# A change to a kernel

A Trainium2 kernel in raw Bass. Each change is traced through the code before it is run; then its result is given, and at the end why.

## The inputs

From the reference program:

~~~python
kernel_name = 'mk_adj_preln_d4_adj_256_f06fb8'
~~~

The reference program's inputs, by name, type and shape:

~~~text
x: float32 [64, 256, 256]
adj: int32 [64, 256, 256]
L0_gnn_Wqkv: float32 [768, 256]
L0_gnn_bqkv: float32 [768]
L0_gnn_Wo: float32 [256, 256]
L0_gnn_bo: float32 [256]
L0_gnn_ln1_g: float32 [256]
L0_gnn_ln1_b: float32 [256]
L0_gnn_W1: float32 [1024, 256]
L0_gnn_b1: float32 [1024]
L0_gnn_W2: float32 [256, 1024]
L0_gnn_b2: float32 [256]
L0_gnn_ln2_g: float32 [256]
L0_gnn_ln2_b: float32 [256]
L1_gnn_W_msg: float32 [256, 256]
L1_gnn_W_upd: float32 [256, 256]
L1_gnn_bias: float32 [256]
L2_gnn_W: float32 [4, 256, 64]
L2_gnn_a_src: float32 [4, 5, 64]
L2_gnn_a_dst: float32 [4, 5, 64]
L2_gnn_bias: float32 [4, 64]
L2_gnn_ln_gamma: float32 [4, 64]
L2_gnn_ln_beta: float32 [4, 64]
L3_gnn_Wq: float32 [256, 256]
L3_gnn_Wk: float32 [256, 256]
L3_gnn_Wv: float32 [256, 256]
L3_gnn_Wo: float32 [256, 256]
L3_gnn_bo: float32 [256]
~~~

## The kernel

This version passes the check below. Parts that the changes do not touch are left out, as marked.

~~~python
from contextlib import ExitStack
import numpy as np
import concourse.bass as bass
from concourse import mybir
ALU = mybir.AluOpType
ACT = mybir.ActivationFunctionType
AX = mybir.AxisListType
F32 = mybir.dt.float32
BF16 = mybir.dt.bfloat16
I32 = mybir.dt.int32
P = 128
N = 256
D = 256
NT = N // P
KT = D // P
HEADS, HD = 8, 32
H2, HO = 4, 64
TYPES = 5
FF = 1024
FT = FF // P
EC = 2 * H2 * TYPES
ES = H2 * TYPES
HUGE = 3.0e38
MASKED = -float(2 ** 100)
SLOPE = 0.01
EPS_PRE, EPS_L2 = 1e-5, 1e-6
QSCALE = float(np.float32(1.0 / np.sqrt(HD)))
GROUP = 4
EVEN = 0.25 * N * N
OTHERS = 3 + H2 * (7 * TYPES + 2 * (TYPES - 1))
ROWS = ["bv", "bo0", "ln1_g", "ln1_b", "b2", "ln2_g", "ln2_b", "l1_bias", "l2_g", "l2_b", "bo3"]
COLS = {"bq": (0, 2), "bk": (2, 2), "ln1_g": (4, 2), "ln1_b": (6, 2), "b1": (8, FT), "l2_bias": (8 + FT, 2)}
NCOLS = 10 + FT
LN_NO = {("A", "pre"): 0, ("B", "post1"): 0, ("B", "post2"): 1, ("B", "pre"): 2, ("C", "pre"): 0, ("D", "pre"): 0}
HEADS_IN_ORDER = {"A": (0, 1, 2, 3, 4, 5, 6, 7), "C": (0, 1, 2, 3), "D": (2, 3, 0, 1, 6, 7, 4, 5)}
NO = {s: {h: k for k, h in enumerate(HEADS_IN_ORDER[s])} for s in "ACD"}
def eight(s):
    h = HEADS_IN_ORDER[s]
    return (("scores", 0), ("top", h[0]), ("top", h[1]), ("exp", h[0]), ("exp", h[1]), ("scores", 1), ("top", h[2]), ("top", h[3]),
            ("turn", h[0]), ("move", h[0]), ("exp", h[2]), ("turn", h[1]), ("move", h[1]), ("exp", h[3]), ("scores", 2), ("top", h[4]), ("top", h[5]),
            ("turn", h[2]), ("move", h[2]), ("exp", h[4]), ("turn", h[3]), ("move", h[3]), ("exp", h[5]),
            ("recip", 0), ("weigh", 0), ("spread", 0), ("normal", 0),
            ("scores", 3), ("top", h[6]), ("top", h[7]), ("turn", h[4]), ("move", h[4]), ("exp", h[6]), ("turn", h[5]), ("move", h[5]), ("exp", h[7]),
            ("turn", h[6]), ("move", h[6]), ("turn", h[7]), ("move", h[7]), ("recip", 1), ("weigh", 1), ("spread", 1), ("normal", 1))
FOUR = (("scores", 0), ("more", 0), ("slope", 0), ("top", 0), ("slope", 1), ("exp", 0), ("top", 1), ("exp", 1),
# ... lines 46 to 48 left out
STEPS = {
# ... lines 50 to 60 left out
LAG = {"A": 0, "B": 2, "C": 3, "D": 4}
FIRST_STEP = {"A": 0, "B": 23, "C": 28, "D": 16}
UNROLLED = 4
TURNS = ("ADDABDAADDDACBCDACBCDDABADDBDDDBDACDBACDDAADBACCACDACADDBDCAACBDDCDDBDDADCBADCAADDAABACCCDDCADBBACAC"
         "ADADADCBADBABCDAACCDAABBCABCADCCCADBAACCDAAAADCABCBCBDACABACCCDBACDAADDCDBCCCDAADA")
LN = {"ln_stats": 2, "ln_aggr": 2, "ln_var": 1, "ln_rstd": 1, "ln_z": 2, "zT_psum": 1, "hT_ready": 1}
HEADS_OF_8 = {"v_psum": 1, "v_ready": 1, "q_psum": 1, "k_psum": 1, "s_psum": 8, "negmax": 16, "probs": 16, "pT_psum": 8, "pT_ready": 8,
              "rinv": 2, "rwide": 2, "pv_done": 2, "rT_psum": 2, "rT_ready": 2, "ctxT_ready": 2, "wo_psum": 1}
PER_GRAPH = {
# ... lines 70 to 80 left out
def build(nc, x, adj, wqkv0, wo0, w1, w2, wl1, wl2, w2t, ablk, wqkv3, wo3, rows, cols, out):
# ... lines 82 to 86 left out
    with ExitStack() as ctx:
        def sb(name, shape, dt=F32):
            return ctx.enter_context(nc.sbuf_tensor(name, shape, dt))
        def of(stages, name, shape, dt=F32):
            return {s: sb(f"{name}_{s}", shape, dt) for s in stages}
        wqkv_s = {"A": sb("wqkv0_s", [P, KT, 3 * D]), "D": sb("wqkv3_s", [P, KT, 3 * D])}
        wo_s = {"A": sb("wo0_s", [P, KT, D]), "D": sb("wo3_s", [P, KT, D])}
        w1_s = sb("w1_s", [P, KT, FF])
        w2_s = sb("w2_s", [P, FT, D])
        wl1_s = sb("wl1_s", [P, KT, 2 * D])
        wl2_s = sb("wl2_s", [P, KT, D + ES])
        ablk_s = sb("ablk_s", [P, KT, EC])
        wlr_s = sb("wlr_s", [P, KT, H2, HD])
        unit = sb("unit", [P, 3])
        rows_s = sb("rows_s", [P, len(ROWS), D])
        cols_s = sb("cols_s", [P, NCOLS])
        lnb2 = sb("lnb2", [P, D])
        ident = sb("ident", [P, P])
# ... lines 105 to 118 left out
        pr, pT = of("ACD", "pr", [P, GROUP, NT, N]), of("ACD", "pT", [P, GROUP, NT, N])
# ... lines 120 to 129 left out
        esd, other = sb("esd", [P, NT, ES]), sb("other", [P, NT, N], BF16)
        xbias = of("CD", "xbias", [P, NT, D])
        o2 = sb("o2", [P, NT, D])
        hst, hmv = sb("hst", [P, 8, 6]), sb("hmv", [P, 8, 2])
        hvar, hrs = sb("hvar", [P, 8]), sb("hrs", [P, 8])
        xo = sb("xo", [P, NT, D])
        upd = r2
        rwide = ctxT
        ww, uu = pT["C"], pr["C"]
        c2 = rT["C"]
        mtmp = rT["A"]
        dst_rows, part = pT["C"][:, 0, 0], pT["C"][:, 1]
        w2t_s = pT["A"][:, 0]
        bank = {s: [ctx.enter_context(nc.psum_tensor(f"bank_{s}{b}", [P, 2, 256], F32)) for b in range(2)] for s in "ABCD"}
        sems = {s: {n: ctx.enter_context(nc.semaphore(f"{n}_{s}")) for n in PER_GRAPH[s]} for s in "ABCD"}
        weights_loaded = ctx.enter_context(nc.semaphore("weights_loaded"))
        consts_set = ctx.enter_context(nc.semaphore("consts_set"))
        ones_set = ctx.enter_context(nc.semaphore("ones_set"))
        eye_ready = ctx.enter_context(nc.semaphore("eye_ready"))
        wait_carried = ctx.enter_context(nc.semaphore("wait_carried"))
        wa_psum = ctx.enter_context(nc.semaphore("wa_psum"))
        wa_ready = ctx.enter_context(nc.semaphore("wa_ready"))
        def row(name):
            return rows_s[:, ROWS.index(name), :]
        def rowt(name):
            r = ROWS.index(name)
            return rows_s[:, r:r + 1, :].broadcast_to([P, NT, D])
        def col(name, k):
            c = COLS[name][0] + k
            return cols_s[:, c:c + 1]
        def sem(s, name):
            return sems[s][name]
        def nth(s, name, at, k):
            (loop, place), lag = at
            per = PER_GRAPH[s][name]
            return loop * (UNROLLED * per) + (k + (place - lag - 1) * per)
        def past(s, name, at):
            return nth(s, name, at, 0)
        def graph(at):
            (loop, place), lag = at
            return loop * UNROLLED + (place - lag - 1)
        def later(at):
            return not (isinstance(at[0][0], int) and graph(at) < 1)
        def flat(pair):
            return pair[:].rearrange("p a c -> p (a c)")
        def in_turn():
            given = dict.fromkeys("ABCD", 0)
            for s in TURNS:
                k = FIRST_STEP[s] + given[s]
                given[s] += 1
                yield (s, LAG[s], *STEPS[s][k]) if k < len(STEPS[s]) else (s, LAG[s] - 1, *STEPS[s][k - len(STEPS[s])])
            assert all(given[s] == len(STEPS[s]) for s in "ABCD")
        ROUND = list(in_turn())
        LAGS = [step[1] for step in ROUND]
        first = -(-(max(LAGS) + 2) // UNROLLED)
        last = (graphs + min(LAGS) + 1) // UNROLLED
        LOOP = range(first, last)
        OPENING = [(0, i) for i in range(min(LAGS), first * UNROLLED)]
        CLOSING = [(0, i) for i in range(last * UNROLLED, graphs + max(LAGS) + 1)]
        def known(turn):
            return isinstance(turn[0], int)
        def steps_at(turn):
            for s, lag, what, *arg in ROUND:
                if not known(turn) or 0 <= graph((turn, lag)) < graphs:
                    yield s, (turn, lag), what, arg
        block = ctx.enter_context(nc.Block())
        @block.sync
        def _(sp):
            for dst, src in ((wqkv_s["A"], wqkv0), (wo_s["A"], wo0), (w1_s, w1), (w2_s, w2), (wl1_s, wl1),
                             (w2t_s, w2t), (ablk_s, ablk), (wqkv_s["D"], wqkv3), (wo_s["D"], wo3)):
                sp.dma_start(dst[:] if dst is not w2t_s else dst, src.rearrange("(t p) n -> p t n", p=P)).then_inc(weights_loaded, 16)
            sp.dma_start(wl2_s[:, :, 0:D], wl2.rearrange("(t p) n -> p t n", p=P)).then_inc(weights_loaded, 16)
            sp.dma_start(rows_s[:], rows).then_inc(weights_loaded, 16)
            sp.dma_start(cols_s[:], cols).then_inc(weights_loaded, 16)
            def load(s, at):
                if later(at):
                    if s == "A":
                        sp.wait_ge(sem("A", "adjf_ready"), past("A", "adjf_ready", at))
                        sp.sem_inc(wait_carried, 1)
                        sp.wait_ge(sem("A", "ln_z"), past("A", "ln_z", at))
                        sp.sem_inc(wait_carried, 1)
                    if s == "B":
                        sp.wait_ge(sem("B", "adjf_ready"), past("B", "adjf_ready", at))
                        sp.sem_inc(wait_carried, 1)
                        sp.wait_ge(sem("B", "xa_ready"), past("B", "xa_ready", at))
                        sp.sem_inc(wait_carried, 1)
                    if s == "C":
                        sp.wait_ge(sem("C", "beyond_col"), past("C", "beyond_col", at))
                        sp.sem_inc(wait_carried, 1)
                        sp.wait_ge(sem("C", "edges"), past("C", "edges", at))
                        sp.sem_inc(wait_carried, 1)
                    if s == "D":
                        sp.wait_ge(sem("D", "mask_ready"), past("D", "mask_ready", at))
                        sp.sem_inc(wait_carried, 1)
                sp.dma_start(adji[s][:], adj_v[graph(at)]).then_inc(sem(s, "adj_loaded"), 16)
                if s in "AB":
                    sp.dma_start(xin[s][:], x_v[graph(at)]).then_inc(sem(s, "x_loaded"), 16)
            def store(at):
                sp.wait_ge(sem("D", "out_ready"), nth("D", "out_ready", at, 1))
                sp.sem_inc(wait_carried, 1)
                sp.dma_start(out_v[graph(at)], xo[:]).then_inc(sem("D", "out_stored"), 16)
            def go(turn):
                for s in "ABCD":
                    if not known(turn) or 0 <= graph((turn, LAG[s] - 1)) < graphs:
                        load(s, (turn, LAG[s] - 1))
                if not known(turn) or 0 <= graph((turn, LAG["D"])) < graphs:
                    store((turn, LAG["D"]))
            until = (graphs + min(LAG.values()) - 1) // UNROLLED
            for i in range(min(LAGS) - 1, LOOP.start * UNROLLED):
                go((0, i))
            with sp.Fori(LOOP.start, until) as loop:
                for place in range(UNROLLED):
                    go((loop, place))
            for i in range(until * UNROLLED, graphs + max(LAGS) + 1):
                go((0, i))
            sp.wait_ge(sem("D", "out_stored"), 16 * graphs)
        @block.gpsimd
        def _(pool):
            nc.gpsimd.memset(power[:], -0.5).then_inc(consts_set, 1)
            nc.gpsimd.memset(ones[:], 1.0).then_inc(consts_set, 1)
            nc.gpsimd.memset(ident[:], 0.0).then_inc(consts_set, 1)
            nc.gpsimd.memset(identb[:], 0.0).then_inc(consts_set, 1)
            nc.gpsimd.memset(off_diagonal[:], MASKED).then_inc(consts_set, 1)
            pool.wait_ge(consts_set, 5)
            for m in (ident, identb):
                nc.gpsimd.affine_select(out=m[:], in_=m[:], compare_op=ALU.not_equal, fill=1.0, base=0,
                                        pattern=[[-1, P]], channel_multiplier=1).then_inc(eye_ready, 1)
            for t in range(NT):
                nc.gpsimd.affine_select(out=off_diagonal[:, t, :], in_=off_diagonal[:, t, :], compare_op=ALU.not_equal, fill=0.0,
                                        base=t * P, pattern=[[-1, N]], channel_multiplier=1).then_inc(eye_ready, 1)
            pool.wait_ge(weights_loaded, 16 * 12)
            nc.gpsimd.tensor_tensor(lnb2[:], row("ln1_b"), row("b2"), ALU.add).then_inc(eye_ready, 1)
            pool.wait_ge(eye_ready, 5)
            def go(turn):
                for s, at, what, arg in steps_at(turn):
                    if what == "stats":
                        n = LN_NO[s, arg[0]]
                        pool.wait_ge(sem(s, "ln_var"), nth(s, "ln_var", at, n + 1))
                        pool.sem_inc(wait_carried, 1)
                        nc.gpsimd.tensor_tensor(rstd[s][:], var[s][:], power[:, 0:NT], ALU.pow).then_inc(sem(s, "ln_rstd"), 1)
                    if s == "A" and what == "scale":
                        pool.wait_ge(sem("A", "ln_z"), nth("A", "ln_z", at, 2))
                        pool.sem_inc(wait_carried, 1)
                        if later(at):
                            pool.wait_ge(sem("A", "r1_ready"), past("A", "r1_ready", at))
                            pool.sem_inc(wait_carried, 1)
                        nc.gpsimd.tensor_scalar(hb[:], z["A"][:], 0.0, None, ALU.max).then_inc(sem("A", "hb_ready"), 1)
                        pool.wait_ge(sem("A", "hb_ready"), nth("A", "hb_ready", at, 1))
                        pool.sem_inc(wait_carried, 1)
                        nc.gpsimd.tensor_tensor(hb[:], hb[:], rowt("bo0"), ALU.add).then_inc(sem("A", "hb_ready"), 1)
                    if s == "B" and what == "prepare":
                        pool.wait_ge(sem("B", "adj_loaded"), nth("B", "adj_loaded", at, 16))
                        pool.sem_inc(wait_carried, 1)
                        if later(at):
                            pool.wait_ge(sem("B", "msg_psum"), past("B", "msg_psum", at))
                            pool.sem_inc(wait_carried, 1)
                        nc.gpsimd.tensor_copy(adjf["B"][:], adji["B"][:]).then_inc(sem("B", "adjf_ready"), 1)
                        pool.wait_ge(sem("B", "x_loaded"), nth("B", "x_loaded", at, 16))
                        pool.sem_inc(wait_carried, 1)
                        nc.gpsimd.tensor_tensor(xin["B"][:], xin["B"][:], rowt("ln2_b"), ALU.add).then_inc(sem("B", "xplus"), 1)
                    if s == "B" and what == "scale" and arg[0] == "post1":
                        pool.wait_ge(sem("B", "ln_z"), nth("B", "ln_z", at, 2))
                        pool.sem_inc(wait_carried, 1)
                        if later(at):
                            pool.wait_ge(sem("B", "r2_ready"), past("B", "r2_ready", at))
                            pool.sem_inc(wait_carried, 1)
                        nc.gpsimd.tensor_tensor(r1n[:], z["B"][:], rowt("ln1_g"), ALU.mult).then_inc(sem("B", "r1n_ready"), 1)
                        pool.wait_ge(sem("B", "r1n_ready"), nth("B", "r1n_ready", at, 1))
                        pool.sem_inc(wait_carried, 1)
                        nc.gpsimd.tensor_tensor(r1n[:], r1n[:], lnb2[:, None, :].broadcast_to([P, NT, D]), ALU.add)\
                            .then_inc(sem("B", "r1n_ready"), 1)
                    if s == "C" and what == "scale":
                        pool.wait_ge(sem("B", "xb_ready"), nth("B", "xb_ready", at, 2))
                        pool.sem_inc(wait_carried, 1)
                        if later(at):
                            pool.wait_ge(sem("C", "xc_ready"), past("C", "xc_ready", at))
                            pool.sem_inc(wait_carried, 1)
                        nc.gpsimd.tensor_tensor(xbias["C"][:], xb[:], rowt("l2_b"), ALU.add).then_inc(sem("C", "x_bias"), 1)
                    if s == "D" and what == "scale":
                        pool.wait_ge(sem("C", "xc_ready"), nth("C", "xc_ready", at, 8))
                        pool.sem_inc(wait_carried, 1)
                        if later(at):
                            pool.wait_ge(sem("D", "out_ready"), past("D", "out_ready", at))
                            pool.sem_inc(wait_carried, 1)
                        nc.gpsimd.tensor_tensor(xbias["D"][:], xc[:], rowt("bo3"), ALU.add).then_inc(sem("D", "x_bias"), 1)
                    if what == "types_mean":
                        pool.wait_ge(sem("C", "hln_var"), nth("C", "hln_var", at, 1))
                        pool.sem_inc(wait_carried, 1)
                        nc.gpsimd.tensor_tensor(hrs[:], hvar[:], power[:], ALU.pow).then_inc(sem("C", "hln_rstd"), 1)
            for turn in OPENING:
                go(turn)
            with pool.Fori(LOOP.start, LOOP.stop) as loop:
                for place in range(UNROLLED):
                    go((loop, place))
            for turn in CLOSING:
                go(turn)
        @block.scalar
        def _(act):
            act.wait_ge(weights_loaded, 16 * 12)
            act.wait_ge(wa_psum, 1)
            act.wait_ge(consts_set, 5)
            wa = bank["A"][0]
            nc.scalar.activation(wl2_s[:, :, D:D + ES], wa[:, :, 0:ES], ACT.Copy).then_inc(wa_ready, 1)
            act.wait_ge(ones_set, 2)
            nc.scalar.activation(wlr_s[:, :, :, 0], wa[:, :, 0:ES].rearrange("p k (h t) -> p k h t", t=TYPES)[:, :, :, 0], ACT.Copy)\
                .then_inc(wa_ready, 1)
            for k in range(KT):
                nc.scalar.activation(wlr_s[:, k, :, 1:1 + TYPES], wa[:, k, ES:EC].rearrange("p (h t) -> p h t", t=TYPES), ACT.Copy)\
                    .then_inc(wa_ready, 1)
            act.wait_ge(ones_set, 5)
            def go(turn):
                for s, at, what, arg in steps_at(turn):
                    b = bank[s]
                    if s == "A" and what == "prepare":
                        act.wait_ge(sem("A", "adj_loaded"), nth("A", "adj_loaded", at, 16))
                        if later(at):
                            act.wait_ge(sem("A", "mask_step"), past("A", "mask_step", at))
                        nc.scalar.activation(adjf["A"][:], adji["A"][:], ACT.Copy).then_inc(sem("A", "adjf_ready"), 1)
                    if s == "C" and what == "prepare":
                        act.wait_ge(sem("C", "adj_loaded"), nth("C", "adj_loaded", at, 16))
                        if later(at):
                            act.wait_ge(sem("C", "lr_psum"), past("C", "lr_psum", at))
                        nc.scalar.activation(spare[:], adji["C"][:], ACT.Square, bias=power[:, 0:1], accum_out=beyond_col[:])\
                            .then_inc(sem("C", "beyond_col"), 1)
                    if what == "relu" and arg[0] == "post1":
                        act.wait_ge(sem("B", "zT_psum"), nth("B", "zT_psum", at, 1))
                        for k in range(KT):
                            nc.scalar.activation(hT["B"][:, k, :], b[1][:, k, :], ACT.Identity,
                                                 bias=col("ln1_b", k), scale=col("ln1_g", k)).then_inc(sem("B", "hT_ready"), 1)
                    if what == "relu" and arg[0] == "pre":
                        act.wait_ge(sem(s, "zT_psum"), nth(s, "zT_psum", at, 2 if s == "B" else 1))
                        nc.scalar.activation(hT[s][:], b[0 if s == "B" else 1][:], ACT.Relu).then_inc(sem(s, "hT_ready"), 1)
                    if s == "A" and what == "k":
                        act.wait_ge(sem("A", "k_psum"), nth("A", "k_psum", at, 1))
                        for g in range(2):
                            nc.scalar.activation(kT["A"][:, g, :], b[0][:, g, :], ACT.Identity, bias=col("bk", g)).then_inc(sem("A", "k_ready"), 1)
                    if s == "D" and what == "v":
                        act.wait_ge(sem("D", "v_psum"), nth("D", "v_psum", at, 1))
                        nc.scalar.activation(vp["D"][:], b[0][:], ACT.Copy).then_inc(sem("D", "v_ready"), 1)
                    if s == "D" and what == "k":
                        act.wait_ge(sem("D", "k_psum"), nth("D", "k_psum", at, 1))
                        nc.scalar.activation(kT["D"][:], b[0][:], ACT.Copy).then_inc(sem("D", "k_ready"), 1)
                    if what == "slope":
                        h = arg[0]
                        act.wait_ge(sem("C", "s_psum"), nth("C", "s_psum", at, h + 1))
                        act.wait_ge(sem("C", "more"), nth("C", "more", at, h + 1))
                        nc.scalar.activation(ww[:, h], b[h % 2][:], ACT.Relu, scale=SLOPE - 1.0).then_inc(sem("C", "z_slope"), 1)
                    if what == "exp":
                        h = arg[0]
                        act.wait_ge(sem(s, "negmax"), nth(s, "negmax", at, 2 * NO[s][h] + 2))
                        for t in range(NT):
                            nc.scalar.activation(pr[s][:, h % GROUP, t, :], pr[s][:, h % GROUP, t, :], ACT.Exp, scale=-1.0,
                                                 bias=nmax[s][:, h, t:t + 1], accum_out=rsum[s][:, t, h:h + 1]).then_inc(sem(s, "probs"), 1)
                    if what == "move":
                        h = arg[0]
                        act.wait_ge(sem(s, "pT_psum"), nth(s, "pT_psum", at, NO[s][h] + 1))
                        nc.scalar.activation(pT[s][:, h % GROUP], b[h % 2][:], ACT.Copy).then_inc(sem(s, "pT_ready"), 1)
                    if what == "spread":
                        g = arg[0]
                        act.wait_ge(sem(s, "rT_psum"), nth(s, "rT_psum", at, g + 1))
                        if s == "C":
                            nc.scalar.activation(rT["C"][:], b[1][:], ACT.Copy).then_inc(sem("C", "rT_ready"), 1)
                        else:
                            nc.scalar.activation(rT[s][:, g, :], b[1][:, 0, :], ACT.Copy).then_inc(sem(s, "rT_ready"), 1)
                    if what == "ff1" and arg[0] % 2 == 0:
                        f = arg[0]
                        act.wait_ge(sem("B", "ff1_psum"), nth("B", "ff1_psum", at, f + 1))
                        for u in range(2):
                            nc.scalar.activation(ffT[:, 2 * f + u, :], b[0][:, u, :], ACT.Relu, bias=col("b1", 2 * f + u))\
                                .then_inc(sem("B", "ff_act"), 1)
                    if what == "msg":
                        act.wait_ge(sem("B", "l1_psum"), nth("B", "l1_psum", at, 1))
                        nc.scalar.activation(hm[:, :, 0:D], b[1][:], ACT.Copy).then_inc(sem("B", "hm_ready"), 1)
                    if what == "pairs":
                        act.wait_ge(sem("C", "lr_psum"), nth("C", "lr_psum", at, 1))
                        nc.scalar.activation(lr[:, 0, :], b[0][:, 0, :], ACT.Identity, bias=unit[:, 0:1], scale=unit[:, 1:2]).then_inc(sem("C", "lr_ready"), 1)
                    if what == "h2":
                        t = arg[0]
                        act.wait_ge(sem("C", "l2_psum"), nth("C", "l2_psum", at, t + 1))
                        nc.scalar.activation(vp["C"][:, t, :], b[t][:, 0, :], ACT.Copy).then_inc(sem("C", "h2_ready"), 1)
                    if what == "types_out":
                        act.wait_ge(sem("C", "ctxT_ready"), nth("C", "ctxT_ready", at, 1))
                        for k in range(KT):
                            nc.scalar.activation(c2[:, k, :], ctxT["C"][:, k, :], ACT.Relu, bias=col("l2_bias", k)).then_inc(sem("C", "c2_ready"), 1)
            for turn in OPENING:
                go(turn)
            with act.Fori(LOOP.start, LOOP.stop) as loop:
                for place in range(UNROLLED):
                    go((loop, place))
            for turn in CLOSING:
                go(turn)
        @block.tensor
        def _(pe):
            def mm(o, lhsT, rhs, start, stop, **k):
                return nc.tensor.matmul(o, lhsT, rhs, start=start, stop=stop, **k)
            pe.wait_ge(weights_loaded, 16 * 12)
            pe.wait_ge(eye_ready, 4)
            for d in range(KT):
                for k in range(KT):
                    m = mm(bank["A"][0][:, d, 0:EC], w2t_s[:, k, d * P:(d + 1) * P], ablk_s[:, k, :], k == 0, k == KT - 1)
            m.then_inc(wa_psum, 1)
            pe.wait_ge(wa_ready, 2 + KT)
            pe.wait_ge(ones_set, 5)
            def apart(s1, p1, s2, p2):
                rows_of = [{h % GROUP for h in HEADS_IN_ORDER[s][2 * p:2 * p + 2]} for s, p in ((s1, p1), (s2, p2))]
                return s1 != s2 and not rows_of[0] & rows_of[1]
            def go(turn):
                steps = list(steps_at(turn))
                joined = False
                for (s, at, what, arg), after in zip(steps, [*steps[1:], None]):
                    b = bank[s]
                    if what == "adj_turn":
                        pe.wait_ge(sem("A", "adjf_ready"), nth("A", "adjf_ready", at, 1))
                        if later(at):
                            pe.wait_ge(sem("A", "r1_ready"), past("A", "r1_ready", at))
                        for k in range(NT):
                            for t in range(NT):
                                m = nc.tensor.transpose(b[0][:, k, t * P:(t + 1) * P], adjf["A"][:, t, k * P:(k + 1) * P], ident[:])
                        m.then_inc(sem("A", "adjT_psum"), 1)
# ... lines 449 to 461 left out
                            pe.wait_ge(sem("A", "mask_step"), nth("A", "mask_step", at, 1))
                        elif later(at):
                            pe.wait_ge(sem("D", "out_ready"), past("D", "out_ready", at))
# ... lines 465 to 488 left out
                                pe.wait_ge(sem("C", "h2_ready"), nth("C", "h2_ready", at, 2))
                                pe.wait_ge(sem("C", "mask_ready"), nth("C", "mask_ready", at, 1))
                                pe.wait_ge(sem("C", "edges"), nth("C", "edges", at, 1))
                            if s == "C" and p == 1:
                                pe.wait_ge(sem("C", "negmax"), nth("C", "negmax", at, 4))
# ... lines 494 to 596 left out
                        pe.wait_ge(sem("C", "hT_ready"), nth("C", "hT_ready", at, 1))
                        pe.wait_ge(sem("C", "beyond_col"), nth("C", "beyond_col", at, 1))
                        if later(at):
                            pe.wait_ge(sem("C", "o2_ready"), past("C", "o2_ready", at))
# ... lines 601 to 603 left out
                        m.then_inc(sem("C", "lr_psum"), 1)
# ... lines 605 to 607 left out
                            pe.wait_ge(sem("C", "lr_ready"), nth("C", "lr_ready", at, 2))
                        else:
                            pe.wait_ge(sem("C", "beyond_flag"), nth("C", "beyond_flag", at, 1))
                        for k in range(KT):
                            m = mm(flat(b[t])[:, 0:D + ES], hT["C"][:, k, t * P:(t + 1) * P], wl2_s[:, k, :], k == 0, k == KT - 1)
                        m.then_inc(sem("C", "l2_psum"), 1)
                    if what == "weigh" and s == "C":
                        k = arg[0]
                        pe.wait_ge(sem("C", "pT_ready"), nth("C", "pT_ready", at, 3 + k))
# ... lines 617 to 621 left out
                        m.then_inc(sem("C", "pv_done"), 1)
                    if what == "spread" and s == "C":
                        pe.wait_ge(sem("C", "rwide"), nth("C", "rwide", at, 2))
                        for k in range(KT):
                            for t in range(NT):
                                m = nc.tensor.transpose(b[1][:, k, t * P:(t + 1) * P], rwide["C"][:, k, t * P:(t + 1) * P], ident[:])
                        m.then_inc(sem("C", "rT_psum"), 1)
                    if what == "types_out":
                        pe.wait_ge(sem("C", "c2_ready"), nth("C", "c2_ready", at, 2))
                        for t in range(NT):
                            for k in range(KT):
                                m = nc.tensor.transpose(b[0][:, t, k * P:(k + 1) * P], c2[:, k, t * P:(t + 1) * P], ident[:])
                        m.then_inc(sem("C", "c2_psum"), 1)
            for turn in OPENING:
                go(turn)
            with pe.Fori(LOOP.start, LOOP.stop) as loop:
                for place in range(UNROLLED):
                    go((loop, place))
            for turn in CLOSING:
                go(turn)
        @block.vector
        def _(dve):
            V = nc.vector
            V.memset(wlr_s[:], 0.0).then_inc(ones_set, 1)
            V.memset(hm[:], 1.0).then_inc(ones_set, 1)
            dve.wait_ge(weights_loaded, 16 * 12)
            dve.wait_ge(eye_ready, 5)
            for k, some in enumerate((slice(1, 2), slice(0, 1), slice(1, 1 + TYPES))):
                V.tensor_reduce(unit[:, k:k + 1], ident[:].rearrange("p (h d) -> p h d", d=HD)[:, :, some], AX.XY, ALU.add).then_inc(ones_set, 1)
            def normalise_from(s, name):
                return {("A", "pre"): ("A", "x_loaded", 16, 0, xin["A"]), ("B", "post1"): ("A", "r1_ready", 1, 0, r1),
                        ("B", "post2"): ("B", "r2_ready", 1, 1, r2), ("B", "pre"): ("B", "xa_ready", 1, 1, xa),
                        ("C", "pre"): ("B", "xb_ready", 1, 1, xb), ("D", "pre"): ("C", "xc_ready", H2, H2, xc)}[s, name]
            def go(turn):
                for s, at, what, arg in steps_at(turn):
                    b = bank[s]
                    if what == "stats":
                        n = LN_NO[s, arg[0]]
                        of_stage, name, k, more, src = normalise_from(s, arg[0])
                        for t in range(NT):
                            dve.wait_ge(sem(of_stage, name), nth(of_stage, name, at, k + more * t))
                            V.bn_stats(st[s][:, t, :], src[:, t, :]).then_inc(sem(s, "ln_stats"), 1)
                        for t in range(NT):
                            dve.wait_ge(sem(s, "ln_stats"), nth(s, "ln_stats", at, 2 * n + t + 1))
                            dve.sem_inc(wait_carried, 1)
                            V.bn_aggr(mv[s][:, t, :], st[s][:, t, :]).then_inc(sem(s, "ln_aggr"), 1)
                        dve.wait_ge(sem(s, "ln_aggr"), nth(s, "ln_aggr", at, 2 * n + 2))
                        V.tensor_scalar(var[s][:], mv[s][:, :, 1], EPS_PRE, None, ALU.add).then_inc(sem(s, "ln_var"), 1)
                    if what == "scale" and arg[0] == "post2":
                        dve.wait_ge(sem("B", "ln_aggr"), nth("B", "ln_aggr", at, 4))
# ... lines 672 to 689 left out
                        dve.wait_ge(sem("A", "adjT_psum"), nth("A", "adjT_psum", at, 1))
                        V.tensor_tensor(mtmp[:], b[0][:], adjf["A"][:], ALU.max).then_inc(sem("A", "mask_step"), 1)
                        dve.wait_ge(sem("A", "mask_step"), nth("A", "mask_step", at, 1))
                        V.scalar_tensor_tensor(mask["A"][:], mtmp[:], 0.0, off_diagonal[:], ALU.is_le, ALU.mult)\
                            .then_inc(sem("A", "mask_ready"), 1)
                    if s == "C" and what == "prepare":
                        dve.wait_ge(sem("C", "adj_loaded"), nth("C", "adj_loaded", at, 16))
                        V.tensor_scalar(mask["C"][:], adji["C"][:], 0.0, MASKED, ALU.is_equal, ALU.mult).then_inc(sem("C", "mask_ready"), 1)
                    if s == "D" and what == "prepare":
                        dve.wait_ge(sem("D", "adj_loaded"), nth("D", "adj_loaded", at, 16))
                        V.tensor_scalar(mask["D"][:], adji["D"][:], 0.0, MASKED, ALU.is_le, ALU.mult).then_inc(sem("D", "mask_ready"), 1)
                    if s == "A" and what == "v":
                        dve.wait_ge(sem("A", "v_psum"), nth("A", "v_psum", at, 1))
                        V.tensor_tensor(vp["A"][:], b[0][:], rowt("bv"), ALU.add).then_inc(sem("A", "v_ready"), 1)
                    if s == "A" and what == "q":
                        dve.wait_ge(sem("A", "q_psum"), nth("A", "q_psum", at, 1))
                        for g in range(2):
                            V.tensor_scalar(qT["A"][:, g, :], b[1][:, g, :], col("bq", g), QSCALE, ALU.add, ALU.mult)\
                                .then_inc(sem("A", "q_ready"), 1)
                    if s == "D" and what == "q":
                        dve.wait_ge(sem("D", "q_psum"), nth("D", "q_psum", at, 1))
                        V.tensor_scalar(qT["D"][:], b[1][:], QSCALE, None, ALU.mult).then_inc(sem("D", "q_ready"), 1)
                    if what == "top" and s != "C":
# ... lines 713 to 717 left out
                        for t in range(NT):
                            V.tensor_tensor_reduce(pr[s][:, h % GROUP, t, :], b[h % 2][:, t, :], mask[s][:, t, :],
                                                   -1.0, HUGE, ALU.add, ALU.min, nmax[s][:, h, t:t + 1]).then_inc(sem(s, "negmax"), 1)
                    if what == "edges":
                        dve.wait_ge(sem("C", "beyond_flag"), nth("C", "beyond_flag", at, 1))
                        dve.sem_inc(wait_carried, 1)
                        has_others = dve.value_load(beyond_flag[0:1, 0:1])
                        with dve.If(has_others):
                            dve.wait_ge(sem("C", "h2_ready"), nth("C", "h2_ready", at, 2))
                            for t in range(NT):
                                V.tensor_copy(esd[:, t, :], b[t][:, 1, 0:ES]).then_inc(sem("C", "others"), 1)
                            dve.wait_ge(sem("C", "lr_ready"), nth("C", "lr_ready", at, 2))
                            V.memset(lr[:, 0, :], 0.0).then_inc(sem("C", "others"), 1)
                            n = 3
                            for h in range(H2):
                                for t in range(TYPES):
                                    c = h * TYPES + t
                                    dve.wait_ge(sem("C", "others"), nth("C", "others", at, n))
# ... lines 736 to 738 left out
                                            .then_inc(sem("C", "others"), 1)
                                    V.tensor_scalar(other[:], adji["C"][:], float(t + 1), None, ALU.is_equal).then_inc(sem("C", "others"), 1)
                                    n += 5
                                    dve.wait_ge(sem("C", "others"), nth("C", "others", at, n))
# ... lines 743 to 745 left out
                                            .then_inc(sem("C", "others"), 1)
                                    n += NT
                                    if t > 0:
                                        dve.wait_ge(sem("C", "others"), nth("C", "others", at, n))
                                        for u in range(NT):
                                            V.tensor_tensor(uu[:, h, u, :], uu[:, h, u, :], part[:, u, :], ALU.add).then_inc(sem("C", "others"), 1)
                                        n += NT
                            assert n == OTHERS
                            dve.wait_ge(sem("C", "others"), nth("C", "others", at, OTHERS))
                            dve.sem_inc(sem("C", "edges"), 1)
                        with dve.Else():
                            dve.sem_inc(sem("C", "others"), OTHERS)
                            dve.sem_inc(sem("C", "edges"), 1)
                    if what == "more":
                        p = arg[0]
                        has_others = dve.value_load(beyond_flag[0:1, 0:1])
                        with dve.If(has_others):
                            for r in range(2):
                                h = 2 * p + r
                                dve.wait_ge(sem("C", "s_psum"), nth("C", "s_psum", at, h + 1))
                                V.tensor_tensor(b[r][:], b[r][:], uu[:, h], ALU.add).then_inc(sem("C", "more"), 1)
                        with dve.Else():
                            dve.sem_inc(sem("C", "more"), 2)
                    if what == "top" and s == "C":
                        h = arg[0]
                        dve.wait_ge(sem("C", "more"), nth("C", "more", at, h + 1))
                        dve.wait_ge(sem("C", "z_slope"), nth("C", "z_slope", at, h + 1))
                        dve.sem_inc(wait_carried, 1)
                        for t in range(NT):
                            V.tensor_tensor_reduce(pr["C"][:, h, t, :], b[h % 2][:, t, :], ww[:, h, t, :],
                                                   -1.0, HUGE, ALU.add, ALU.min, nmax["C"][:, h, t:t + 1]).then_inc(sem("C", "negmax"), 1)
                    if what == "recip":
                        g = arg[0]
                        some = slice(GROUP * g, GROUP * (g + 1))
                        dve.wait_ge(sem(s, "probs"), nth(s, "probs", at, 2 * GROUP * (g + 1)))
                        V.reciprocal(rinv[s][:, :, some], rsum[s][:, :, some]).then_inc(sem(s, "rinv"), 1)
                        dve.wait_ge(sem(s, "rinv"), nth(s, "rinv", at, g + 1))
                        for k in range(KT) if s == "C" else (g,):
# ... lines 784 to 791 left out
                            dve.wait_ge(sem("C", "pv_done"), nth("C", "pv_done", at, 2))
                            V.tensor_tensor(ctxT["C"][:], b[0][:], rT["C"][:], ALU.mult).then_inc(sem("C", "ctxT_ready"), 1)
# ... lines 794 to 796 left out
                    if s == "A" and what == "attn_add":
                        dve.wait_ge(sem("A", "wo_psum"), nth("A", "wo_psum", at, 1))
                        dve.wait_ge(sem("A", "hb_ready"), nth("A", "hb_ready", at, 2))
                        if later(at):
                            dve.wait_ge(sem("B", "ln_z"), nth("B", "ln_z", at, 2 - PER_GRAPH["B"]["ln_z"]))
                        V.tensor_tensor(r1[:], b[0][:], hb[:], ALU.add).then_inc(sem("A", "r1_ready"), 1)
                    if s == "D" and what == "attn_add":
                        dve.wait_ge(sem("D", "wo_psum"), nth("D", "wo_psum", at, 1))
                        dve.wait_ge(sem("D", "x_bias"), nth("D", "x_bias", at, 1))
                        if later(at):
                            dve.wait_ge(sem("D", "out_stored"), past("D", "out_stored", at))
                        V.tensor_tensor(xo[:], b[0][:], xbias["D"][:], ALU.add).then_inc(sem("D", "out_ready"), 1)
                    if what == "ff1" and arg[0] % 2 == 1:
                        f = arg[0]
# ... lines 811 to 814 left out
                    if what == "ff_add":
                        t = arg[0]
                        dve.wait_ge(sem("B", "ff2_psum"), nth("B", "ff2_psum", at, t + 1))
                        dve.wait_ge(sem("B", "r1n_ready"), nth("B", "r1n_ready", at, 2))
                        V.tensor_tensor(r2[:, t, :], b[t][:, 0, :], r1n[:, t, :], ALU.add).then_inc(sem("B", "r2_ready"), 1)
                    if what == "upd":
                        dve.wait_ge(sem("B", "l1_psum"), nth("B", "l1_psum", at, 2))
                        V.tensor_tensor(upd[:], b[0][:], rowt("l1_bias"), ALU.add).then_inc(sem("B", "upd_ready"), 1)
                    if what == "mean_add":
                        j = arg[0]
# ... lines 825 to 836 left out
                        if later(at):
                            dve.wait_ge(sem("C", "ln_z"), past("C", "ln_z", at))
                            dve.wait_ge(sem("C", "x_bias"), past("C", "x_bias", at))
                        V.scalar_tensor_tensor(xb[:, j, :], upd[:, j, :], 0.0, xa[:, j, :], ALU.max, ALU.add).then_inc(sem("B", "xb_ready"), 1)
                    if what == "pairs":
                        dve.wait_ge(sem("C", "lr_psum"), nth("C", "lr_psum", at, 1))
                        V.tensor_scalar(beyond_flag[:], b[1][:, 1, N - 1:N], EVEN + 1.0, None, ALU.is_gt).then_inc(sem("C", "beyond_flag"), 1)
                        dve.wait_ge(sem("C", "lr_ready"), nth("C", "lr_ready", at, 1))
                        V.tensor_scalar(lr[:, 1, :], b[0][:, 0, :], unit[:, 2:3], unit[:, 1:2], ALU.mult, ALU.add).then_inc(sem("C", "lr_ready"), 1)
                    if what == "types_add":
                        dve.wait_ge(sem("C", "c2_psum"), nth("C", "c2_psum", at, 1))
                        V.tensor_tensor(o2[:], b[0][:], vp["C"][:], ALU.add).then_inc(sem("C", "o2_ready"), 1)
                    if what == "types_mean":
                        dve.wait_ge(sem("C", "o2_ready"), nth("C", "o2_ready", at, 1))
# ... lines 851 to 857 left out
                        dve.wait_ge(sem("C", "hln_aggr"), nth("C", "hln_aggr", at, 8))
                        V.tensor_scalar(hvar[:], hmv[:, :, 1], EPS_L2, None, ALU.add).then_inc(sem("C", "hln_var"), 1)
                    if what == "types_gain":
                        for t in range(NT):
# ... lines 862 to 865 left out
                    if what == "types_end":
                        t = arg[0]
                        dve.wait_ge(sem("C", "o2_gain"), nth("C", "o2_gain", at, H2 * (t + 1)))
                        dve.wait_ge(sem("C", "hln_rstd"), nth("C", "hln_rstd", at, 1))
                        dve.wait_ge(sem("C", "x_bias"), nth("C", "x_bias", at, 1))
                        if t == 0 and later(at):
                            dve.wait_ge(sem("D", "ln_z"), past("D", "ln_z", at))
                            dve.wait_ge(sem("D", "x_bias"), past("D", "x_bias", at))
                        for h in range(H2):
                            some, u = slice(HO * h, HO * (h + 1)), H2 * t + h
                            V.scalar_tensor_tensor(xc[:, t, some], o2[:, t, some], hrs[:, u:u + 1], xbias["C"][:, t, some],
                                                   ALU.mult, ALU.add).then_inc(sem("C", "xc_ready"), 1)
            for turn in OPENING:
                go(turn)
            with dve.Fori(LOOP.start, LOOP.stop) as loop:
                for place in range(UNROLLED):
                    go((loop, place))
            for turn in CLOSING:
                go(turn)
def kernel(**inputs):
    import concourse.bacc as bacc
    from concourse.bass_utils import run_bass_kernel_spmd
    a = {n: np.asarray(v) for n, v in inputs.items()}
    d = np.float32
    def spread(v):
        return np.broadcast_to(np.asarray(v).reshape(1, D), (P, D))
    def columns(v):
        return np.asarray(v).reshape(-1, P).T
# ... lines 894 to 916 left out
    args = [nc.dram_tensor(n, v.shape, mybir.dt.from_np(v.dtype), kind="ExternalInput").ap() for n, v in arrays.items()]
    out = nc.dram_tensor("out", a["x"].shape, F32, kind="ExternalOutput").ap()
# ... lines 919 to 922 left out
~~~

## The check

Each version is built for the chip and then run in the instruction-level simulator with its race detector on. The run must end, and the outputs must be finite and agree with the reference within bounds. A version can fail by a data race, a semaphore race, a deadlock, NaN or inf, wrong values, a read of memory that it has not written, or a refusal by the build. The simulator fills memory that was never written with NaN and refuses most reads of bytes that still belong to an earlier tile. The race detector takes semaphore waits and drains, with what follows from them, as order. Queue order serves between TensorE's matmuls and transposes, except in the row-tile case below; on another engine it does not order a compute instruction's write after an earlier compute instruction's read, whatever the distance. It also counts as data races, when nothing orders them, two engines on one PSUM bank and 32-partition quadrant, reads included; two matmuls from different row tiles of one tiling mode into one bank and quadrant; and two Pool instructions in which different Q7 cores both read or both write the same 16 partitions, the cores being counted from each operand's start partition. A wait on an engine's compute instruction covers its earlier compute instructions. Most reads of SBUF or PSUM bytes last written under another tensor's name are refused, padding included.

## Change 1, to the kernel above

~~~diff
--- before.py
+++ after.py
@@ -139,15 +139,17 @@
         c2 = rT["C"]
         mtmp = rT["A"]
         dst_rows, part = pT["C"][:, 0, 0], pT["C"][:, 1]
-        w2t_s = pT["A"][:, 0]
+        w2t_s = z["D"][:]
         bank = {s: [ctx.enter_context(nc.psum_tensor(f"bank_{s}{b}", [P, 2, 256], F32)) for b in range(2)] for s in "ABCD"}
         sems = {s: {n: ctx.enter_context(nc.semaphore(f"{n}_{s}")) for n in PER_GRAPH[s]} for s in "ABCD"}
         weights_loaded = ctx.enter_context(nc.semaphore("weights_loaded"))
+        weights_of_A = ctx.enter_context(nc.semaphore("weights_of_A"))
         consts_set = ctx.enter_context(nc.semaphore("consts_set"))
         ones_set = ctx.enter_context(nc.semaphore("ones_set"))
         eye_ready = ctx.enter_context(nc.semaphore("eye_ready"))
         wait_carried = ctx.enter_context(nc.semaphore("wait_carried"))
         wa_psum = ctx.enter_context(nc.semaphore("wa_psum"))
+        lnb2_ready = ctx.enter_context(nc.semaphore("lnb2_ready"))
         wa_ready = ctx.enter_context(nc.semaphore("wa_ready"))
         def row(name):
             return rows_s[:, ROWS.index(name), :]
@@ -195,12 +197,6 @@
         block = ctx.enter_context(nc.Block())
         @block.sync
         def _(sp):
-            for dst, src in ((wqkv_s["A"], wqkv0), (wo_s["A"], wo0), (w1_s, w1), (w2_s, w2), (wl1_s, wl1),
-                             (w2t_s, w2t), (ablk_s, ablk), (wqkv_s["D"], wqkv3), (wo_s["D"], wo3)):
-                sp.dma_start(dst[:] if dst is not w2t_s else dst, src.rearrange("(t p) n -> p t n", p=P)).then_inc(weights_loaded, 16)
-            sp.dma_start(wl2_s[:, :, 0:D], wl2.rearrange("(t p) n -> p t n", p=P)).then_inc(weights_loaded, 16)
-            sp.dma_start(rows_s[:], rows).then_inc(weights_loaded, 16)
-            sp.dma_start(cols_s[:], cols).then_inc(weights_loaded, 16)
             def load(s, at):
                 if later(at):
                     if s == "A":
@@ -235,7 +231,20 @@
                 if not known(turn) or 0 <= graph((turn, LAG["D"])) < graphs:
                     store((turn, LAG["D"]))
             until = (graphs + min(LAG.values()) - 1) // UNROLLED
-            for i in range(min(LAGS) - 1, LOOP.start * UNROLLED):
+            def weights(dst, src, loaded):
+                sp.dma_start(dst, src.rearrange("(t p) n -> p t n", p=P)).then_inc(loaded, 16)
+            go((0, min(LAGS) - 1))
+            weights(wqkv_s["A"][:], wqkv0, weights_of_A)
+            sp.dma_start(cols_s[:], cols).then_inc(weights_of_A, 16)
+            sp.dma_start(rows_s[:, 0:2], rows[:, 0:2]).then_inc(weights_of_A, 16)
+            weights(wo_s["A"][:], wo0, weights_of_A)
+            weights(w2t_s, w2t, weights_loaded)
+            weights(ablk_s[:], ablk, weights_loaded)
+            weights(wl2_s[:, :, 0:D], wl2, weights_loaded)
+            sp.dma_start(rows_s[:, 2:], rows[:, 2:]).then_inc(weights_loaded, 16)
+            for dst, src in ((w1_s, w1), (w2_s, w2), (wl1_s, wl1), (wqkv_s["D"], wqkv3), (wo_s["D"], wo3)):
+                weights(dst[:], src, weights_loaded)
+            for i in range(min(LAGS), LOOP.start * UNROLLED):
                 go((0, i))
             with sp.Fori(LOOP.start, until) as loop:
                 for place in range(UNROLLED):
@@ -257,9 +266,12 @@
             for t in range(NT):
                 nc.gpsimd.affine_select(out=off_diagonal[:, t, :], in_=off_diagonal[:, t, :], compare_op=ALU.not_equal, fill=0.0,
                                         base=t * P, pattern=[[-1, N]], channel_multiplier=1).then_inc(eye_ready, 1)
-            pool.wait_ge(weights_loaded, 16 * 12)
-            nc.gpsimd.tensor_tensor(lnb2[:], row("ln1_b"), row("b2"), ALU.add).then_inc(eye_ready, 1)
-            pool.wait_ge(eye_ready, 5)
+            pool.wait_ge(eye_ready, 4)
+            pool.wait_ge(weights_of_A, 16 * 4)
+            def prepare_rest():
+                pool.wait_ge(weights_loaded, 16 * 8)
+                nc.gpsimd.tensor_tensor(lnb2[:], row("ln1_b"), row("b2"), ALU.add).then_inc(lnb2_ready, 1)
+                pool.wait_ge(lnb2_ready, 1)
             def go(turn):
                 for s, at, what, arg in steps_at(turn):
                     if what == "stats":
@@ -316,7 +328,9 @@
                         pool.wait_ge(sem("C", "hln_var"), nth("C", "hln_var", at, 1))
                         pool.sem_inc(wait_carried, 1)
                         nc.gpsimd.tensor_tensor(hrs[:], hvar[:], power[:], ALU.pow).then_inc(sem("C", "hln_rstd"), 1)
-            for turn in OPENING:
+            go(OPENING[0])
+            prepare_rest()
+            for turn in OPENING[1:]:
                 go(turn)
             with pool.Fori(LOOP.start, LOOP.stop) as loop:
                 for place in range(UNROLLED):
@@ -325,18 +339,20 @@
                 go(turn)
         @block.scalar
         def _(act):
-            act.wait_ge(weights_loaded, 16 * 12)
-            act.wait_ge(wa_psum, 1)
+            act.wait_ge(weights_of_A, 16 * 4)
             act.wait_ge(consts_set, 5)
-            wa = bank["A"][0]
-            nc.scalar.activation(wl2_s[:, :, D:D + ES], wa[:, :, 0:ES], ACT.Copy).then_inc(wa_ready, 1)
-            act.wait_ge(ones_set, 2)
-            nc.scalar.activation(wlr_s[:, :, :, 0], wa[:, :, 0:ES].rearrange("p k (h t) -> p k h t", t=TYPES)[:, :, :, 0], ACT.Copy)\
-                .then_inc(wa_ready, 1)
-            for k in range(KT):
-                nc.scalar.activation(wlr_s[:, k, :, 1:1 + TYPES], wa[:, k, ES:EC].rearrange("p (h t) -> p h t", t=TYPES), ACT.Copy)\
+            def prepare_rest():
+                act.wait_ge(weights_loaded, 16 * 8)
+                act.wait_ge(wa_psum, 1)
+                wa = bank["C"][0]
+                nc.scalar.activation(wl2_s[:, :, D:D + ES], wa[:, :, 0:ES], ACT.Copy).then_inc(wa_ready, 1)
+                act.wait_ge(ones_set, 2)
+                nc.scalar.activation(wlr_s[:, :, :, 0], wa[:, :, 0:ES].rearrange("p k (h t) -> p k h t", t=TYPES)[:, :, :, 0], ACT.Copy)\
                     .then_inc(wa_ready, 1)
-            act.wait_ge(ones_set, 5)
+                for k in range(KT):
+                    nc.scalar.activation(wlr_s[:, k, :, 1:1 + TYPES], wa[:, k, ES:EC].rearrange("p (h t) -> p h t", t=TYPES), ACT.Copy)\
+                        .then_inc(wa_ready, 1)
+                act.wait_ge(ones_set, 5)
             def go(turn):
                 for s, at, what, arg in steps_at(turn):
                     b = bank[s]
@@ -411,7 +427,9 @@
                         act.wait_ge(sem("C", "ctxT_ready"), nth("C", "ctxT_ready", at, 1))
                         for k in range(KT):
                             nc.scalar.activation(c2[:, k, :], ctxT["C"][:, k, :], ACT.Relu, bias=col("l2_bias", k)).then_inc(sem("C", "c2_ready"), 1)
-            for turn in OPENING:
+            go(OPENING[0])
+            prepare_rest()
+            for turn in OPENING[1:]:
                 go(turn)
             with act.Fori(LOOP.start, LOOP.stop) as loop:
                 for place in range(UNROLLED):
@@ -422,14 +440,16 @@
         def _(pe):
             def mm(o, lhsT, rhs, start, stop, **k):
                 return nc.tensor.matmul(o, lhsT, rhs, start=start, stop=stop, **k)
-            pe.wait_ge(weights_loaded, 16 * 12)
+            pe.wait_ge(weights_of_A, 16 * 4)
             pe.wait_ge(eye_ready, 4)
-            for d in range(KT):
-                for k in range(KT):
-                    m = mm(bank["A"][0][:, d, 0:EC], w2t_s[:, k, d * P:(d + 1) * P], ablk_s[:, k, :], k == 0, k == KT - 1)
-            m.then_inc(wa_psum, 1)
-            pe.wait_ge(wa_ready, 2 + KT)
-            pe.wait_ge(ones_set, 5)
+            def prepare_rest():
+                pe.wait_ge(weights_loaded, 16 * 8)
+                for d in range(KT):
+                    for k in range(KT):
+                        m = mm(bank["C"][0][:, d, 0:EC], w2t_s[:, k, d * P:(d + 1) * P], ablk_s[:, k, :], k == 0, k == KT - 1)
+                m.then_inc(wa_psum, 1)
+                pe.wait_ge(wa_ready, 2 + KT)
+                pe.wait_ge(ones_set, 5)
             def apart(s1, p1, s2, p2):
                 rows_of = [{h % GROUP for h in HEADS_IN_ORDER[s][2 * p:2 * p + 2]} for s, p in ((s1, p1), (s2, p2))]
                 return s1 != s2 and not rows_of[0] & rows_of[1]
@@ -632,7 +652,9 @@
                             for k in range(KT):
                                 m = nc.tensor.transpose(b[0][:, t, k * P:(k + 1) * P], c2[:, k, t * P:(t + 1) * P], ident[:])
                         m.then_inc(sem("C", "c2_psum"), 1)
-            for turn in OPENING:
+            go(OPENING[0])
+            prepare_rest()
+            for turn in OPENING[1:]:
                 go(turn)
             with pe.Fori(LOOP.start, LOOP.stop) as loop:
                 for place in range(UNROLLED):
@@ -644,10 +666,12 @@
             V = nc.vector
             V.memset(wlr_s[:], 0.0).then_inc(ones_set, 1)
             V.memset(hm[:], 1.0).then_inc(ones_set, 1)
-            dve.wait_ge(weights_loaded, 16 * 12)
-            dve.wait_ge(eye_ready, 5)
-            for k, some in enumerate((slice(1, 2), slice(0, 1), slice(1, 1 + TYPES))):
-                V.tensor_reduce(unit[:, k:k + 1], ident[:].rearrange("p (h d) -> p h d", d=HD)[:, :, some], AX.XY, ALU.add).then_inc(ones_set, 1)
+            dve.wait_ge(eye_ready, 4)
+            dve.wait_ge(weights_of_A, 16 * 4)
+            def prepare_rest():
+                dve.wait_ge(weights_loaded, 16 * 8)
+                for k, some in enumerate((slice(1, 2), slice(0, 1), slice(1, 1 + TYPES))):
+                    V.tensor_reduce(unit[:, k:k + 1], ident[:].rearrange("p (h d) -> p h d", d=HD)[:, :, some], AX.XY, ALU.add).then_inc(ones_set, 1)
             def normalise_from(s, name):
                 return {("A", "pre"): ("A", "x_loaded", 16, 0, xin["A"]), ("B", "post1"): ("A", "r1_ready", 1, 0, r1),
                         ("B", "post2"): ("B", "r2_ready", 1, 1, r2), ("B", "pre"): ("B", "xa_ready", 1, 1, xa),
@@ -875,7 +899,9 @@
                             some, u = slice(HO * h, HO * (h + 1)), H2 * t + h
                             V.scalar_tensor_tensor(xc[:, t, some], o2[:, t, some], hrs[:, u:u + 1], xbias["C"][:, t, some],
                                                    ALU.mult, ALU.add).then_inc(sem("C", "xc_ready"), 1)
-            for turn in OPENING:
+            go(OPENING[0])
+            prepare_rest()
+            for turn in OPENING[1:]:
                 go(turn)
             with dve.Fori(LOOP.start, LOOP.stop) as loop:
                 for place in range(UNROLLED):
~~~

### Trace

1. The diff, in its order.
- `w2t_s` moves from `pT["A"][:, 0]` to `z["D"][:]`. New semaphores are `weights_of_A` and `lnb2_ready`.
- SP: the twelve weight DMAs leave the front. `go((0, min(LAGS) - 1))` comes first, then four DMAs on `weights_of_A`, then a list on `weights_loaded`. `rows` is split into 0:2 and 2:.
- Pool: waits `eye_ready` 4 and `weights_of_A` 64. The `lnb2` add moves into `prepare_rest` behind `weights_loaded` 128.
- ACT: its weight copies move into `prepare_rest` and read `bank["C"][0]`.
- PE: the `wa` matmuls move into `prepare_rest` and write `bank["C"][0]`.
- DVE: the `unit` reductions move into `prepare_rest`.
- Four engines run `go(OPENING[0])`, `prepare_rest()`, then `OPENING[1:]`.

2. What does `OPENING[0]` contain? A has `FIRST_STEP` 0 and exactly `len(STEPS["A"])` turns, so it never takes the `LAG - 1` branch. The lags are therefore A 0, B 1 or 2, C 2 or 3, D 3 or 4, and `min(LAGS)` is 0. `first` is ceil(6/4) = 2, so OPENING is turns 0 to 7. `graph` is `place - lag - 1`. At turn 0 it is -1 for A and lower for the rest, so `steps_at` yields nothing. `go(OPENING[0])` is empty, and `prepare_rest` precedes every graph step. A's graph 0 runs at turn 1. A step that reads a late weight ahead of `prepare_rest` is thus impossible.

3. Does SP's order feed turn 1? `go((0, -1))` gives A's load graph((0, -1), -1) = -1, so nothing is loaded there. The weights are issued next, then turn 0 loads A's graph 0. SP reaches no wait on `prepare_rest`. D's and C's loads come at later turns. There is no cycle through SP.

4. Can the preparation deadlock? DVE increments `ones_set` twice before any wait, then three times after its DMA waits, reaching 5. Pool's `eye_ready` now reaches 2 + NT = 4, and PE and DVE ask for 4. PE's matmuls raise `wa_psum` to 1 after DMA waits only. ACT then increments `wa_ready` 1 + 1 + KT = 4 times, matching PE's `2 + KT`. `lnb2_ready` goes to 1 and is waited for at 1. All counts are reachable, so nothing here hangs.

5. `weights_of_A`: the lines are `wqkv_s["A"]`, `cols_s`, `rows_s[:, 0:2]` and `wo_s["A"]`. That is four DMAs of 16, in total 64, and the waits are `16 * 4`. Rows 0 and 1 are `bv` and `bo0`, the rows A uses on printed lines. The wait takes the full sum, so all four have landed.

6. `weights_loaded`: the count by hand is w2t 16, ablk 32, wl2 48, rows 2: 64, then the loop of five: w1 80, w2 96, wl1 112, wqkv3 128, wo3 144. That is nine DMAs. The old code had nine in its loop plus wl2, rows and cols, so twelve, with waits of `16 * 12`. Four on one semaphore and eight on the other would make twelve, but splitting `rows` gives thirteen. Every `prepare_rest` waits for `weights_loaded` at `16 * 8` = 128, while 144 arrive.

7. Does issue order on the SP queue rescue that wait? All nine are issued back to back, with no SP wait between them. The Trainium skill's page "DMA: Bandwidth & Descriptors" states that completion is not FIFO per issuing engine, that up to 16 engines finish independently, and that with several DMAs in flight on one semaphore a threshold can be filled by a later DMA's early increments. Here 128 can come from the first eight complete with none of wo3, or from sixteen increments of wo3 and its neighbours while w2t or w2 still lacks some. Different sets of increments can meet the wait, and the remaining 16 are not ordered with it.

8. What follows for data? PE reads `w2t_s` and `ablk_s` straight after the wait, and Pool reads rows `ln1_b` and `b2`. None has a proof that its DMA has landed. D's projection out of `wo_s["D"]` is in left-out lines, but no printed line waits for 144. Later waits such as `adj_loaded` use other semaphores and come only after the reads in `prepare_rest`, so they do not order those reads. So there is also an unordered DMA write against PE reads of `w2t_s` and `ablk_s`. The time gap to D's graph 0, at turn 4 or 5, probably gives right numbers, but by itself it is no order.

9. Bank C as scratch: is a bank collision possible? PE writes `bank["C"][0]` columns 0:40 of both halves. ACT waits for `wa_psum` before reading, and PE waits for `wa_ready` 4 before any graph step. C's later DVE reads of the bank wait for C semaphores that PE raises after that. This closes. The two `d` groups share one bank, but they run one after the other: group d = 0 has finished accumulating before d = 1 starts and clears the bits, and data is not cleared.

10. `z["D"]` as staging: `w2t_s` is indexed `[:, k, d * P:(d + 1) * P]`, which needs [P, 2, 256]. Its declaration is left out (partly left out: kernel). DMA and PE use it under the name of z_D, so no foreign-name read arises. D's first scaling at turn 4 or later depends on C's `xc_ready`, which follows PE's preparation. Only the short DMA wait leaves this buffer exposed.

11. `wlr_s` is memset by DVE under `ones_set` 1, and ACT waits for `ones_set` 2 before its first write to it. `wl2_s[:, :, D:]` is disjoint from the DMA of 0:D. `unit` is complete at `ones_set` 5, which ACT waits for. `hm` is set before `ones_set` 2. These places close.

12. Weighing: bank C, the staging tile and the preparation counts hold. The fault met first is `wait_ge(weights_loaded, 16 * 8)` against nine concurrent DMAs. It stands on every schedule, since the ninth increment is never ordered with the wait. The wait itself is met before any of the reads it should protect, so a semaphore race is expected to be reported first, with a data race on a weight buffer as the next candidate. A pass would need the detector to take DMA completions of one queue as ordered, which the page denies.

Verdict before the run: it fails with a semaphore race (chance of passing: 7 in 100).

### Result

The version failed with a semaphore race.

~~~text
SemaphoreRace: Activation (I-1732) waits for semaphore $228 weights_loaded >= 128, which can be met by SP (I-56) (incremented it to 16), SP (I-57) (incremented it to 32), SP (I-58) (incremented it to 48), SP (I-59) (incremented it to 64), SP (I-60) (incremented it to 80), SP (I-61) (incremented it to 96), SP (I-62) (incremented it to 112), SP (I-63) (incremented it to 128) and also by SP (I-57) (incremented it to 32), SP (I-58) (incremented it to 48), SP (I-59) (incremented it to 64), SP (I-60) (incremented it to 80), SP (I-61) (incremented it to 96), SP (I-62) (incremented it to 112), SP (I-63) (incremented it to 128), SP (I-64) (incremented it to 144): on hardware the wait may pass after either.
~~~

## Trying a fix

Steps 6 and 7 found this fault: SP's I-56 to I-64 are the nine DMAs on `weights_loaded`, and Activation's wait for 128 admits either eight listed. All four `prepare_rest` waits carry the slip and need `16 * 9`; `weights_of_A` is counted correctly.

~~~diff
--- before.py
+++ after.py
@@ -270,5 +270,5 @@
             pool.wait_ge(weights_of_A, 16 * 4)
             def prepare_rest():
-                pool.wait_ge(weights_loaded, 16 * 8)
+                pool.wait_ge(weights_loaded, 16 * 9)
                 nc.gpsimd.tensor_tensor(lnb2[:], row("ln1_b"), row("b2"), ALU.add).then_inc(lnb2_ready, 1)
                 pool.wait_ge(lnb2_ready, 1)
@@ -343,5 +343,5 @@
             act.wait_ge(consts_set, 5)
             def prepare_rest():
-                act.wait_ge(weights_loaded, 16 * 8)
+                act.wait_ge(weights_loaded, 16 * 9)
                 act.wait_ge(wa_psum, 1)
                 wa = bank["C"][0]
@@ -444,5 +444,5 @@
             pe.wait_ge(eye_ready, 4)
             def prepare_rest():
-                pe.wait_ge(weights_loaded, 16 * 8)
+                pe.wait_ge(weights_loaded, 16 * 9)
                 for d in range(KT):
                     for k in range(KT):
@@ -670,5 +670,5 @@
             dve.wait_ge(weights_of_A, 16 * 4)
             def prepare_rest():
-                dve.wait_ge(weights_loaded, 16 * 8)
+                dve.wait_ge(weights_loaded, 16 * 9)
                 for k, some in enumerate((slice(1, 2), slice(0, 1), slice(1, 1 + TYPES))):
                     V.tensor_reduce(unit[:, k:k + 1], ident[:].rearrange("p (h d) -> p h d", d=HD)[:, :, some], AX.XY, ALU.add).then_inc(ones_set, 1)
~~~

At 144 each wait needs all nine increments, so only one set can meet it and every late weight has landed before its reader. SP issues all nine before any wait that depends on the preparation, so 144 is reachable. The remaining risk is a fault that the first message hid: the staging in `z["D"]`, whose declaration is left out, or the scratch use of `bank["C"][0]`. Both appear ordered by `wa_ready` and C's `xc_ready`. Chance of passing: 90 in 100.

The patched version passed the check.

The pass confirms that waits on the full sum of nine DMAs clear the message, and it brings out no second fault; the patched version was not run on a chip. The patch cures the fault and keeps the whole change. It gives up nothing sound, though DVE's `prepare_rest`, which reduces only `ident`, now waits for all nine too; DVE's later steps read rows that these DMAs load, such as `rowt("l1_bias")`. The four hunks were tested only together. No other count in the diff falls short.

## Why change 1 failed

The check's rule is that a wait must not be one that different sets of increments can meet. An increment beyond the count is safe when it is ordered after the wait, or after the increments that the wait counted; with nine DMAs in flight and a wait for 128, the ninth is ordered after neither. The Trainium skill's DMA page gives the chip's side: transfers in flight on one semaphore can fill each other's threshold, so a chip would be exposed too. Before the change, twelve DMAs met waits of `16 * 12`, the full sum. No run shows wrong numbers from the short wait.

The trace in hindsight. The trace's forecast was right. Step 6 decided it by its count, and step 7 supplied the completion rule.

Step 4 says that PE's matmuls raise `wa_psum` "after DMA waits only". This is false: PE also passes `pe.wait_ge(eye_ready, 4)`, which Pool meets with 2 + 2 = 4. The finding of no deadlock stands.

Step 3's "SP reaches no wait on `prepare_rest`" holds only through turn 0. At turn 1 SP waits for A's `adjf_ready`, which ACT raises after its preparation. All the weight DMAs are issued by then, so there is still no cycle.

Step 9 says that C's later DVE reads of the bank wait for semaphores that PE raises. In `edges` and C's `top` this holds only through ACT, which raises `h2_ready` and `z_slope` after waiting for `l2_psum` and `s_psum`. The order it finds stands.

The data race that step 8 foresaw was not reported. In the patched version all four `prepare_rest` waits ask for 144, which orders these weights before their readers. Its remark on `wo_s["D"]` rests on left-out lines, as does the shape of `z["D"]` in step 10. The pass supports the findings of steps 4, 9, 10 and 11 in the simulator only.

To carry over. When loads are split or regrouped over semaphores, recount the DMAs on each one and compare 16 times that count with every wait. With the DMAs in flight together, a wait below the full sum does not show that any particular one has landed.
